# A change to a kernel

A Trainium2 kernel in Tile. Each change is traced through the code before it is run; then its result is given, and at the end why.

## The inputs

From the reference program:

~~~python
kernel_name = 'mk_conv_seq_d4_conv_nchw192_85d34d'
~~~

The reference program's inputs, by name, type and shape:

~~~text
x: float32 [4, 192, 56, 56]
L0_conv_bn_gamma: float32 [192]
L0_conv_bn_beta: float32 [192]
L0_conv_qkv_w: float32 [576, 192]
L0_conv_qkv_b: float32 [576]
L0_conv_dm_w: float32 [49, 64, 7, 7]
L0_conv_dm_b: float32 [49]
L0_conv_rel_bias: float32 [49, 6]
L0_conv_proj_w: float32 [192, 192]
L0_conv_proj_b: float32 [192]
L0_conv_c1_w: float32 [768, 192]
L0_conv_c1_b: float32 [768]
L0_conv_c2_w: float32 [192, 768]
L0_conv_c2_b: float32 [192]
L1_conv_wg1: float32 [32, 192]
L1_conv_bn2_g: float32 [32]
L1_conv_bn2_b: float32 [32]
L1_conv_bn2_m: float32 [32]
L1_conv_bn2_v: float32 [32]
L1_conv_wg2: float32 [32, 32]
L1_conv_bg2: float32 [32]
L1_conv_beta: float32 [1]
L1_conv_w1d: float32 [192, 192, 3]
L1_conv_b1d: float32 [192]
L1_conv_bn1_g: float32 [192]
L1_conv_bn1_b: float32 [192]
L1_conv_bn1_m: float32 [192]
L1_conv_bn1_v: float32 [192]
L2_conv_n1g: float32 [192]
L2_conv_n1b: float32 [192]
L2_conv_qkv_w: float32 [576, 192]
L2_conv_qkv_b: float32 [576]
L2_conv_temp: float32 [6, 1, 1]
L2_conv_rpb: float32 [225, 6]
L2_conv_proj_w: float32 [192, 192]
L2_conv_proj_b: float32 [192]
L2_conv_hft_w: float32 [192, 1, 3, 3]
L2_conv_hft_b: float32 [192]
L2_conv_n2g: float32 [192]
L2_conv_n2b: float32 [192]
L2_conv_fc1_w: float32 [768, 192]
L2_conv_fc1_b: float32 [768]
L2_conv_sgn_g: float32 [384]
L2_conv_sgn_b: float32 [384]
L2_conv_sg_w: float32 [384, 1, 3, 3]
L2_conv_sg_b: float32 [384]
L2_conv_fc2_w: float32 [192, 384]
L2_conv_fc2_b: float32 [192]
L3_conv_ln_w: float32 [192]
L3_conv_ln_b: float32 [192]
L3_conv_in_proj_w: float32 [384, 192]
L3_conv_conv_w: float32 [192, 1, 3, 3]
L3_conv_conv_b: float32 [192]
L3_conv_x_proj_w: float32 [4, 20, 192]
L3_conv_dt_proj_w: float32 [4, 192, 12]
L3_conv_dt_proj_b: float32 [4, 192]
L3_conv_A_log: float32 [4, 192, 4]
L3_conv_Ds: float32 [4, 192]
L3_conv_out_norm_w: float32 [192]
L3_conv_out_norm_b: float32 [192]
L3_conv_out_proj_w: float32 [192, 192]
~~~

## The kernel

This version passes the check below. Parts that the changes do not touch are left out, as marked.

~~~python
from contextlib import ExitStack
import numpy as np
import concourse.bacc as bacc
import concourse.bass as bass
import concourse.tile as tile
from concourse import mybir
from concourse.bass_utils import run_bass_kernel_spmd
from concourse.masks import make_identity
F32 = mybir.dt.float32
AF = mybir.ActivationFunctionType
ALU = mybir.AluOpType
AX = mybir.AxisListType
PSUM = bass.MemoryType.PSUM
DRAM = bass.MemoryType.DRAM
B, C, H, W = 4, 192, 56, 56
HW = H * W
HALF = 96
CH = 448
NCHUNK = HW // CH
EPS = 1e-5
HEADS, HD, WIN = 6, 32, 7
# ... lines 22 to 26 left out
WS, STRIDE, PADW = 8, 6, 62
NS, DTR, SCH = 4, 12, 784
NSC = HW // SCH
class Pack:
    def __init__(self, p):
        self.p, self.parts, self.at, self.n = p, [], {}, 0
# ... lines 33 to 37 left out
        self.at[name] = (self.n, a.shape)
# ... lines 39 to 64 left out
def pack_layer01(i):
# ... lines 66 to 88 left out
    conv = np.zeros((2, 64, 4, WIN, 2, K49), np.float32)
# ... lines 90 to 114 left out
def pack_layer2(i):
# ... lines 116 to 132 left out
    bias = g("rpb")[idx]
    p128.add("bias", np.tile(bias.transpose(0, 2, 1), (2, 1, 1)))
# ... lines 135 to 147 left out
    for at in (0, 32):
# ... lines 149 to 161 left out
    tiles = {}
# ... lines 163 to 168 left out
def pixels(ap):
    return ap.rearrange("(h p) n -> p h n", p=HALF)
def bcast(ap, axis, n):
    a = ap.unsqueeze(axis)
    shape = list(a.shape)
    shape[axis] = n
    return a.to_broadcast(shape)
def rows2(ap, w=W):
    return ap.rearrange("p (y x) -> p y x", x=w)
class Norm:
    def __init__(self, nc, pool, parts, groups):
# ... lines 180 to 182 left out
        self.eps = pool.tile([parts, 1], F32, name=f"eps_{parts}_{groups}")
        nc.vector.memset(self.eps, EPS)
    def __call__(self, work, psum, tag, src, out):
# ... lines 186 to 189 left out
        mean = psum.tile([P, CH], F32, name="ln_mean", tag=tag)
# ... lines 191 to 195 left out
        sq = work.tile([P, G, CH], F32, name="ln_sq", tag="ln_sq")
        nc.scalar.activation(sq, xc, AF.Square)
        var = psum.tile([P, CH], F32, name="ln_var", tag=tag)
        for k in range(G):
            nc.tensor.matmul(var, self.ones, sq[:, k], start=(k == 0), stop=(k == G - 1))
        rstd = work.tile([P, CH], F32, name="ln_rstd", tag="ln_rstd")
        nc.scalar.activation(rstd, var, AF.Sqrt, bias=self.eps)
        nc.vector.reciprocal(rstd, rstd)
        for k in range(G):
            nc.vector.tensor_mul(out[:, k], like(xc[:, k]), like(rstd))
def dwconv3(nc, dst, pad, w, b):
    for t in range(9):
        src = pad[:, t // 3 : t // 3 + H, t % 3 : t % 3 + W]
        if t == 0:
            nc.vector.tensor_scalar(dst, src, w[:, 0:1], b, ALU.mult, ALU.add)
        else:
            nc.vector.scalar_tensor_tensor(dst, src, w[:, t : t + 1], dst, ALU.mult, ALU.add)
def zero_border(nc, pad):
    n = H + 2
    nc.gpsimd.memset(pad[:, 0:1, :], 0.0)
    nc.gpsimd.memset(pad[:, n - 1 : n, :], 0.0)
    nc.gpsimd.memset(pad[:, 1 : n - 1, 0:1], 0.0)
    nc.gpsimd.memset(pad[:, 1 : n - 1, n - 1 : n], 0.0)
def layers01(tc, x_in, packs, aps, dst):
    nc = tc.nc
    with ExitStack() as ctx:
        const = ctx.enter_context(tc.tile_pool(name="a_const", bufs=1))
        dram = ctx.enter_context(tc.tile_pool(name="a_dram", bufs=1, space=DRAM))
# ... lines 224 to 228 left out
        with tc.tile_pool(name="a_stat", bufs=2) as sp:
            stats = sp.tile([HALF, 2, B * NCHUNK, nc.vector.BN_STATS_DIM], F32, name="stats", bufs=1)
            for b in range(B):
                xs = sp.tile([HALF, 2, HW], F32, name="xs")
                nc.sync.dma_start(xs, pixels(x_in[b]))
                for h in range(2):
                    for c in range(NCHUNK):
                        nc.vector.bn_stats(stats[:, h, b * NCHUNK + c, :], xs[:, h, c * CH : (c + 1) * CH])
# ... lines 237 to 255 left out
        with tc.tile_pool(name="a_ps0", bufs=1, space=PSUM) as ps0, tc.tile_pool(name="a_sb0", bufs=1) as sb0:
# ... lines 257 to 270 left out
            nc.vector.tensor_copy(bnr, bcast(bn_c, 2, 112))
# ... lines 272 to 298 left out
        with tc.tile_pool(name="a_zero", bufs=1) as zp:
# ... lines 300 to 304 left out
        xp = ctx.enter_context(tc.tile_pool(name="a_x", bufs=2))
        p1 = ctx.enter_context(tc.tile_pool(name="a_1", bufs=1))
        p2 = ctx.enter_context(tc.tile_pool(name="a_2", bufs=2))
        ps_conv = ctx.enter_context(tc.tile_pool(name="a_psc", bufs=2, space=PSUM))
        ps_t = ctx.enter_context(tc.tile_pool(name="a_pst", bufs=2, space=PSUM))
        ps_mm = ctx.enter_context(tc.tile_pool(name="a_psm", bufs=2, space=PSUM))
        ps_acc = ctx.enter_context(tc.tile_pool(name="a_psa", bufs=2, space=PSUM))
# ... lines 312 to 314 left out
        def begin(b):
            x = xp.tile([HALF, 2, HW], F32, name="x")
            nc.sync.dma_start(x, pixels(x_in[b]))
            xr = x.rearrange("p h (a y x) -> p h a y x", a=2, x=W)
            for c in range(7):
                xpc = p2.tile([HALF, 2, 4, 2, W], F32, name="xpc", tag="xpc")
                for h in range(2):
                    nc.scalar.copy(xpc[:, h].rearrange("p i a x -> p a i x"), xr[:, h, :, 4 * c : 4 * c + 4, :])
                vt = p2.tile([112, NG, 4, 64], F32, name="vt", tag="vt")
                for j in range(2):
                    pv = ps_mm.tile([112, 2, C], F32, name="pv", tag="mm")
                    for i in range(2):
                        for h in range(2):
                            nc.tensor.matmul(
                                pv[:, i],
                                xpc[:, h, 2 * j + i].rearrange("p a x -> p (a x)"),
                                w["a96.wv"][:, h],
                                start=(h == 0),
                                stop=(h == 1),
                            )
                    nc.vector.tensor_add(
                        vt[:, :, 2 * j : 2 * j + 2, :].rearrange("p g i c -> p i g c"),
                        pv.rearrange("p i (g c) -> p i g c", c=64),
                        bcast(v_bias, 1, 2).rearrange("p i (g c) -> p i g c", c=64),
                    )
                for a in range(2):
                    y0 = 3 + 28 * a + 4 * c
                    nc.sync.dma_start(
                        vmem[b % 2][:, 3 : 3 + W, y0 : y0 + 4, :].rearrange("g x y c -> x g (y c)"),
                        vt[56 * a : 56 * a + 56].rearrange("p g i c -> p g (i c)"),
                    )
            return x
        def logits(x, hd, attn, rsum, slot):
            q = qk_in[hd % 2]
            xr = x.rearrange("p h (i r x) -> p h i r x", r=2, x=W)
            for c in range(4):
                pq = ps_mm.tile([128, 7, W], F32, name="pqk", tag="mm")
# ... lines 352 to 360 left out
                for r in range(2):
                    i0 = 7 * c + 2 - r
                    s = slice(64 * r, 64 * r + 64)
                    nc.scalar.activation(
                        q[s, i0 : i0 + 7, 3 : 3 + W],
                        pq[s],
                        AF.Identity,
                        bias=qk_bias[s, hd : hd + 1],
                        scale=qk_scale[s],
                    )
            s98 = p2.tile([98, 14, 2, W], F32, name="s98", tag="s98")
            for c in range(4):
                pc = ps_conv.tile([98, 7, W], F32, name="pc")
                for m in range(4):
                    for dx in range(WIN):
                        t = m * WIN + dx
                        nc.tensor.matmul(
                            pc,
                            w["a128.conv"][:, t, :],
# ... lines 380 to 383 left out
                y0 = 7 * (c % 2)
                nc.scalar.activation(
                    s98[:, y0 : y0 + 7, c // 2, :], pc, AF.Identity, bias=rel_bias[:, hd : hd + 1]
                )
            for y0, n in ((0, 5), (5, 5), (10, 4)):
                pt = ps_t.tile([112, 5, 98], F32, name="pt")
                for i in range(n):
                    nc.tensor.transpose(
                        pt[:, i, :], s98[:, y0 + i].rearrange("p a x -> p (a x)"), ident[:98, :98]
                    )
                v = pt[:, :n, :].rearrange("p i (r k) -> p (i r) k", k=K49)
                mx = p2.tile([112, 10], F32, name="mx", tag="mx")
                nc.vector.tensor_reduce(mx[:, : 2 * n], v, AX.X, ALU.max)
                nc.vector.tensor_sub(attn[:, slot, 2 * y0 : 2 * (y0 + n), :], v, bcast(mx[:, : 2 * n], 2, K49))
            nc.scalar.activation(attn[:, slot], attn[:, slot], AF.Exp)
            nc.vector.tensor_reduce(rsum[:, slot], attn[:, slot], AX.X, ALU.add)
            nc.vector.reciprocal(rsum[:, slot], rsum[:, slot])
        def aggregate(b, g, attn, o, dxs):
            og = o[:, :, 64 * g : 64 * g + 64].rearrange("p y (h c) -> p y h c", c=HD)
            for dx in dxs:
# ... lines 404 to 409 left out
                for dy in range(WIN):
                    k = dy * WIN + dx
                    vv = v[:, dy : dy + 28, :].rearrange("p y (h c) -> p y h c", c=HD)
                    wt = bcast(attn[:, :, :, k].rearrange("p h y -> p y h"), 3, HD)
# ... lines 414 to 419 left out
        def normalize(g, rsum, o):
            og = o[:, :, 64 * g : 64 * g + 64].rearrange("p y (h c) -> p y h c", c=HD)
            nc.vector.tensor_mul(og, og, bcast(rsum.rearrange("p h y -> p y h"), 3, HD))
        def mlp(x, o):
            xr = x.rearrange("p h (a n) -> p h a n", a=2)
            for c in range(7):
                px = slice(4 * c * W, 4 * (c + 1) * W)
                ot = p2.tile([HALF, 2, 2, 4, W], F32, name="ot", tag="xpc")
                for h in range(2):
                    pt = ps_mm.tile([HALF, 4, 2, W], F32, name="pot", tag="mm")
                    for i in range(4):
                        nc.tensor.transpose(
                            pt[:, i].rearrange("p a x -> p (a x)"),
# ... lines 433 to 435 left out
                    nc.scalar.copy(ot[:, h].rearrange("p a i x -> p i a x"), pt)
                for h in range(2):
                    pp = ps_mm.tile([HALF, 2, CH // 2], F32, name="pp", tag="mm")
                    for k in range(2):
                        nc.tensor.matmul(
                            pp,
# ... lines 442 to 446 left out
                    nc.vector.scalar_tensor_tensor(
                        xr[:, h, :, px], pp, w["a96.proj_b"][:, h : h + 1], xr[:, h, :, px], ALU.add, ALU.add
                    )
                acc = [ps_acc.tile([HALF, 2, CH // 2], F32, name="pacc", tag="acc") for _ in range(2)]
                for m in range(6):
                    ph = ps_mm.tile([128, 2, CH // 2], F32, name="ph", tag="mm")
                    for k in range(2):
                        nc.tensor.matmul(
                            ph,
                            w["a96.c1T"][:, k, 128 * m : 128 * m + 128],
                            xr[:, k, :, px],
# ... lines 458 to 460 left out
                    hm = p2.tile([128, 2, CH // 2], F32, name="hm", tag="hm")
                    nc.scalar.activation(hm, ph, AF.Gelu, bias=w["a128.c1_b"][:, m : m + 1])
# ... lines 463 to 470 left out
                for h in range(2):
                    nc.vector.scalar_tensor_tensor(
                        xr[:, h, :, px], acc[h], w["a96.c2_b"][:, h : h + 1], xr[:, h, :, px], ALU.add, ALU.add
                    )
        def filters(x):
            gs = p1.tile([32, NCHUNK], F32, name="gs")
            for c in range(NCHUNK):
                pg = ps_mm.tile([32, CH], F32, name="pg", tag="mm")
                for h in range(2):
                    nc.tensor.matmul(
                        pg, w["a96.wg1T"][:, h], x[:, h, c * CH : (c + 1) * CH], start=(h == 0), stop=(h == 1)
                    )
                junk = p2.tile([32, CH], F32, name="junk", tag="hm")
                nc.scalar.activation(junk, pg, AF.Relu, bias=t2, scale=s2, accum_out=gs[:, c : c + 1])
# ... lines 485 to 487 left out
            px = ps_mm.tile([32, 1], F32, name="pxg", tag="mm")
            nc.tensor.matmul(px, w["a32.wg2T"], xg, start=True, stop=True)
            xt = p1.tile([32, 1], F32, name="xt")
            nc.scalar.activation(xt, px, AF.Tanh, bias=w["a32.bg2"])
# ... lines 492 to 494 left out
            psum_s = ps_mm.tile([32, 1], F32, name="pxs", tag="mm")
# ... lines 496 to 503 left out
            plo = ps_mm.tile([HALF, 32], F32, name="plo", tag="mm")
# ... lines 505 to 507 left out
            phi = ps_mm.tile([HALF, 32], F32, name="phi", tag="mm")
# ... lines 509 to 511 left out
            for h in range(2):
# ... lines 513 to 518 left out
                mm = p1.tile([HALF, 1], F32, name="m_max", tag="m_max")
                nc.vector.tensor_reduce(mm, mr, AX.X, ALU.max)
                nc.vector.scalar_tensor_tensor(m, mr, mm, m, ALU.is_equal, ALU.mult)
                pt = ps_mm.tile([32, HALF], F32, name="p_oh", tag="mm")
                nc.tensor.transpose(pt, m, ident[:HALF, :HALF])
                mt = p1.tile([32, HALF], F32, name="m_t", tag="m_t")
                nc.vector.tensor_copy(mt, pt)
                pf = ps_mm.tile([HALF, DCT * DCT], F32, name="p_f", tag="mm")
                nc.tensor.matmul(pf, mt, w["a32.basis"], start=True, stop=True)
                nc.vector.tensor_copy(filt[:, h], pf)
        def gate(b, x):
            yv = p1.tile([HALF, 2], F32, name="yv")
            for h in range(2):
                r1 = p1.tile([HALF, H * DCT], F32, name="pool_x")
                nc.vector.tensor_reduce(r1, x[:, h].rearrange("p (n i) -> p n i", i=H // DCT), AX.X, ALU.add)
                r2 = p1.tile([HALF, DCT * DCT], F32, name="pool_y")
                nc.vector.tensor_reduce(
                    r2.rearrange("p (a b) -> p a b", b=DCT),
                    r1.rearrange("p (a i b) -> p a b i", i=H // DCT, b=DCT),
# ... lines 538 to 544 left out
            py = ps_mm.tile([HALF, 2], F32, name="py", tag="mm")
# ... lines 546 to 557 left out
            for h in range(2):
                nc.scalar.activation(x[:, h], x[:, h], AF.Copy, scale=sc[:, h : h + 1])
            nc.sync.dma_start(pixels(dst[b]), x)
        units = [(b, g) for b in range(B) for g in range(NG)]
        xs, tiles = {}, {}
        def prepare(u, slot):
            b, g = units[u]
            if slot == 0:
                if g == 0:
                    xs[b] = begin(b)
# ... lines 568 to 575 left out
        for u, (b, g) in enumerate(units):
            if g == 0:
                o = p1.tile([112, 28, C], F32, name="o", tag="o")
            attn, rsum = tiles.pop(u)
# ... lines 580 to 586 left out
            if g == NG - 1:
                x = xs.pop(b)
# ... lines 589 to 592 left out
def strided(ap, step, n):
    return bass.AP(ap.tensor, ap.offset, [list(ap.ap[0]), [step, n]] + [list(d) for d in ap.ap[1:]])
def layer2(tc, src, packs, aps, dst):
    nc = tc.nc
    with ExitStack() as ctx:
        const = ctx.enter_context(tc.tile_pool(name="b_const", bufs=1))
# ... lines 599 to 605 left out
        with tc.tile_pool(name="b_ps0", bufs=1, space=PSUM) as ps0:
# ... lines 607 to 631 left out
        pp = ctx.enter_context(tc.tile_pool(name="b_p", bufs=1))
        for b in range(B):
            p = pp.tile([HALF, 2, HW], F32, name="p", tag="p")
            with ExitStack() as stage:
                l2_attention(nc, tc, stage, w, ident, ones, norm, src[b], p)
            with ExitStack() as stage:
                l2_mlp(nc, tc, stage, w, norm, norm_z, src[b], p, dst[b])
def l2_attention(nc, tc, stage, w, ident, ones, norm, src, p):
    p1 = stage.enter_context(tc.tile_pool(name="b_a1", bufs=1))
    p2 = stage.enter_context(tc.tile_pool(name="b_a2", bufs=2))
    ps = stage.enter_context(tc.tile_pool(name="b_aps", bufs=3, space=PSUM))
    ps1 = stage.enter_context(tc.tile_pool(name="b_aps1", bufs=1, space=PSUM))
    xn = p1.tile([97, 2, PADW, PADW], F32, name="xn")
    for k in range(2):
        nc.gpsimd.memset(xn[:, k], 0.0)
    nc.gpsimd.memset(xn[HALF:97, 0, 3 : 3 + H, 3 : 3 + W], 1.0)
# ... lines 648 to 650 left out
    for c in range(NCHUNK):
        xl = p2.tile([HALF, 2, 8, W], F32, name="xl", tag="xl")
        nc.sync.dma_start(xl.rearrange("p h y x -> p h (y x)"), pixels(src)[:, :, c * CH : (c + 1) * CH])
        norm(p2, ps, "mm", xl, xn[:HALF, :, 3 + 8 * c : 11 + 8 * c, 3 : 3 + W])
    def project(quads):
        nq = len(quads)
        xw = p2.tile([97, 2, 2, 4, 64], F32, name="xw", tag="xw")
        at = 0
        while at < nq:
            wy, t = divmod(quads[at], 5)
            n = min(nq - at, 5 - t)
            for k in range(2):
                for g in range(2):
                    y, x = STRIDE * (wy + 5 * g), STRIDE * 2 * t
                    nc.gpsimd.tensor_copy(
                        xw[:, k, g, 2 * at : 2 * (at + n)].rearrange("p w (y x) -> p w y x", x=WS),
                        strided(xn[:, k, y : y + WS, x : x + WS], STRIDE, 2 * n),
                    )
            at += n
        q, kk = (p2.tile([HALF, 2, 2, 4, 64], F32, name=n, tag=n) for n in ("q", "k"))
        for h in range(2):
            for wn, t in (("wq", q), ("wk", kk)):
                pq = ps.tile([HALF, 2, 4, 64], F32, name="pq", tag="mm")
# ... lines 674 to 682 left out
                if wn == "wq":
                    nc.scalar.activation(
                        t[:, h, :, : 2 * nq], pq[:, :, : 2 * nq], AF.Copy, scale=w["b96.temp"][:, h : h + 1]
                    )
                else:
                    nc.scalar.copy(t[:, h, :, : 2 * nq], pq[:, :, : 2 * nq])
        v = p2.tile([128, 2, 2, C], F32, name="v", tag="v")
        for i in range(nq):
            pv = ps.tile([128, 2, C], F32, name="pv", tag="mm")
# ... lines 692 to 703 left out
    def softmax(nq, q, kk, h):
        s = ps1.tile([128, 3, 512], F32, name="s", tag="s")
        for hd in range(3):
            c = slice(32 * hd, 32 * hd + 32)
# ... lines 708 to 718 left out
        nc.vector.tensor_add(
            ev,
            s[:, :, : 128 * nq].rearrange("p h (i j) -> p h i j", j=64),
            bcast(w["b128.bias"][:, 3 * h : 3 * h + 3], 2, 2 * nq),
# ... lines 723 to 725 left out
        nc.vector.tensor_sub(ev, ev, bcast(mx[:, :, : 2 * nq], 3, 64))
        nc.scalar.activation(ev, ev, AF.Exp)
        return e
    def values(quads, v, e, h):
        nq = len(quads)
        et = p2.tile([128, 2, 3, 128], F32, name="et", tag="et")
        for i in range(nq):
            pt = ps.tile([128, 3, 128], F32, name="pt", tag="mm")
            for hd in range(3):
                nc.tensor.transpose(
                    pt[:, hd], e[:, hd, 2 * i : 2 * i + 2].rearrange("p w j -> p (w j)"), ident
                )
            nc.scalar.copy(et[:, i], pt)
        for wx in range(2):
            r = slice(64 * wx, 64 * wx + 64)
            os = ps1.tile([HALF, 2, 2, 2, 64], F32, name=f"os{wx}", tag=f"os{wx}")
            for hd in range(3):
                c = slice(32 * hd, 32 * hd + 32)
# ... lines 744 to 761 left out
    before = None
    for q0 in range(0, 25, 2):
        quads = list(range(q0, min(q0 + 2, 25)))
        q, kk, v = project(quads)
        for h in range(2):
            e = softmax(len(quads), q, kk, h)
            if before is not None:
# ... lines 769 to 771 left out
    for h in range(2):
        o, s = (acc[:, h, j, 3 : 3 + H, 3 : 3 + W] for j in range(2))
        nc.vector.reciprocal(s, s)
        nc.vector.tensor_mul(o, o, s)
    for c in range(NCHUNK):
        for h in range(2):
            po = ps.tile([HALF, 8, W], F32, name="po", tag="mm")
            for k in range(2):
                nc.tensor.matmul(
                    po,
# ... lines 782 to 786 left out
            nc.scalar.activation(
                rows2(p[:, h, c * CH : (c + 1) * CH]), po, AF.Identity, bias=w["b96.proj_b"][:, h : h + 1]
            )
def l2_mlp(nc, tc, stage, w, norm, norm_z, src, p, dst):
    p1 = stage.enter_context(tc.tile_pool(name="b_m1", bufs=1))
    p2 = stage.enter_context(tc.tile_pool(name="b_m2", bufs=2))
    ps = stage.enter_context(tc.tile_pool(name="b_mps", bufs=6, space=PSUM))
    F = W + 2
    def chunk(c):
        return slice(c * CH, (c + 1) * CH)
# ... lines 797 to 806 left out
    def add_up(t, u, n):
        m = n // 2
        uv = bcast(u.rearrange("p (y x) -> p y x", x=m), 3, 2)
        for r in range(2):
            v = t.rearrange("p (y r x s) -> p y r x s", r=2, x=m, s=2)[:, :, r]
            nc.vector.tensor_add(v, v, uv)
# ... lines 813 to 819 left out
    pad = p1.tile([HALF, 2, F, F], F32, name="pad", tag="pad")
    sv = s2.rearrange("p (h y x) -> p h y x", h=2, x=W // 2)
    for h in range(2):
        zero_border(nc, pad[:, h])
        pv = p[:, h].rearrange("p (y r x s) -> p y r x s", r=2, x=W // 2, s=2)
        for r in range(2):
            nc.vector.tensor_sub(
                pad[:, h, 1 + r : 1 + H : 2, 1 : 1 + W].rearrange("p y (x s) -> p y x s", s=2),
                pv[:, :, r],
                bcast(sv[:, h], 3, 2),
            )
    gate = p1.tile([HALF, 2, HW], F32, name="gate", tag="big")
    for h in range(2):
        dwconv3(nc, rows2(gate[:, h]), pad[:, h], w["b96.hft_w"][:, h], w["b96.hft_b"][:, h : h + 1])
        nc.scalar.activation(gate[:, h], gate[:, h], AF.Sigmoid)
        nc.vector.tensor_mul(p[:, h], p[:, h], gate[:, h])
    xn = p1.tile([HALF, 2, HW], F32, name="xn2", tag="pad")
    for c in range(NCHUNK):
        xl = p2.tile([HALF, 2, CH], F32, name="xl2", tag="xl2")
        nc.sync.dma_start(xl, pixels(src)[:, :, chunk(c)])
        nc.gpsimd.tensor_add(p[:, :, chunk(c)], p[:, :, chunk(c)], xl)
        norm(p2, ps, "mm", p[:, :, chunk(c)], xn[:, :, chunk(c)])
    def fc1(m, c):
        pz = ps.tile([128, CH], F32, name="pz", tag="mm")
        for k in range(2):
            nc.tensor.matmul(
                pz,
                w["b96.fc1T"][:, k, 128 * m : 128 * m + 128],
                xn[:, k, chunk(c)],
# ... lines 849 to 851 left out
        return pz
# ... lines 853 to 855 left out
    for c in range(NCHUNK):
        for m in range(3):
            nc.scalar.activation(
                z2[:, m, 1 + 8 * c : 9 + 8 * c, 1 : 1 + W],
                rows2(fc1(3 + m, c)),
                AF.Gelu,
                bias=w["b128.fc1_b"][:, 3 + m : 4 + m],
            )
    for c in range(NCHUNK):
        zc = z2[:, :, 1 + 8 * c : 9 + 8 * c, 1 : 1 + W]
        norm_z(p2, ps, "mm", zc, zc)
        for m in range(3):
            nc.scalar.activation(
                zc[:, m],
                zc[:, m],
                AF.Identity,
                bias=w["b128.sgn_b"][:, m : m + 1],
                scale=w["b128.sgn_g"][:, m : m + 1],
            )
    g = p1.tile([128, 3, HW], F32, name="g", tag="big")
    for m in range(3):
        dwconv3(nc, rows2(g[:, m]), z2[:, m], w["b128.sg_w"][:, m], w["b128.sg_b"][:, m : m + 1])
    for c in range(NCHUNK):
        z1 = p2.tile([128, 3, CH], F32, name="z1", tag="ln_xc")
        for m in range(3):
            nc.scalar.activation(z1[:, m], fc1(m, c), AF.Gelu, bias=w["b128.fc1_b"][:, m : m + 1])
        nc.gpsimd.tensor_mul(z1, z1, g[:, :, chunk(c)])
        out = p2.tile([HALF, 2, CH], F32, name="out2", tag="xl2")
        for h in range(2):
            po = ps.tile([HALF, CH], F32, name="po2", tag="mm")
            for m in range(3):
                nc.tensor.matmul(
                    po, w["b128.fc2T"][:, m, HALF * h : HALF * h + HALF], z1[:, m], start=(m == 0), stop=(m == 2)
                )
            nc.vector.scalar_tensor_tensor(
                out[:, h], po, w["b96.fc2_b"][:, h : h + 1], p[:, h, chunk(c)], ALU.add, ALU.add
            )
        nc.sync.dma_start(pixels(dst)[:, :, chunk(c)], out)
def layer3(tc, src, packs, aps, dst):
    nc = tc.nc
    with ExitStack() as ctx:
        const = ctx.enter_context(tc.tile_pool(name="c_const", bufs=1))
        dram = ctx.enter_context(tc.tile_pool(name="c_dram", bufs=1, space=DRAM))
        w = load_packs(nc, const, packs, aps)
        inT = w["c96.inT"]
        in_b = const.tile([HALF, 4], F32, name="in_b")
        with tc.tile_pool(name="c_ps0", bufs=1, space=PSUM) as ps0:
            pb = ps0.tile([HALF, 4], F32, name="pb")
            for m in range(4):
                for k in range(2):
                    nc.tensor.matmul(
                        pb[:, m : m + 1],
                        inT[:, k, HALF * m : HALF * m + HALF],
                        w["c96.ln_b"][:, k : k + 1],
                        start=(k == 0),
                        stop=(k == 1),
                    )
            nc.vector.tensor_copy(in_b, pb)
        for k in range(2):
            nc.vector.tensor_scalar_mul(inT[:, k], inT[:, k], w["c96.ln_w"][:, k : k + 1])
        a_neg = const.tile([128, 4, 6], F32, name="a_neg")
        nc.scalar.activation(a_neg, w["c128.A_log"], AF.Exp)
        nc.vector.tensor_scalar_mul(a_neg, a_neg, -1.0)
        d_sum = const.tile([HALF, 2], F32, name="d_sum")
        nc.vector.tensor_reduce(d_sum, w["c96.Ds"], AX.X, ALU.add)
        ones = const.tile([HALF, HALF], F32, name="c_ones")
        nc.vector.memset(ones, 1.0 / C)
        eps = const.tile([HALF, 1], F32, name="c_eps")
        nc.vector.memset(eps, EPS)
        ident = const.tile([HALF, HALF], F32, name="c_ident")
        make_identity(nc, ident)
        diag = const.tile([HALF, 2, 9, HALF], F32, name="diag")
        for h in range(2):
            for t in range(9):
# ... lines 930 to 941 stand in the diff
        last = per.tile([128, 2, 6], F32, name="last")
        prods = [[dram.tile([40, HW], F32, name=f"prod{b}_{o}") for o in range(2)] for b in range(B)]
# ... lines 944 to 1071 stand in the diff
            for s in range(2)
            for o in range(2)
            for c in (range(NSC) if s == 0 else reversed(range(NSC)))
        ]
        loaded, sized = {}, {}
        def load(t):
            b, o, s, c = steps[t]
            px = slice(c * SCH, (c + 1) * SCH)
            m = prods[b][o]
            dr = p2.tile([64, SCH], F32, name="dr", tag="dr")
            for h in range(2):
                nc.sync.dma_start(dr[32 * h : 32 * h + DTR], m[20 * s : 20 * s + DTR, px])
            bc = []
            for i in range(2):
                r = 20 * s + DTR + NS * i
                v = p2.tile([128, SCH], F32, name=f"bc{i}", tag=f"bc{i}")
                nc.sync.dma_start(v, bcast(m[r : r + NS, px], 1, 32))
                bc.append(v)
            loaded[t] = (dr, *bc)
        def sizes(t):
            b, o, s, c = steps[t]
            px = slice(c * SCH, (c + 1) * SCH)
            dr, b_, c_ = loaded.pop(t)
            dts, dus = [], []
            k = o + 2 * s
            for h in range(2):
                dts.append(p2.tile([HALF, SCH], F32, name=f"dt{h}", tag=f"dt{h}"))
                dus.append(p2.tile([HALF, SCH], F32, name=f"du{h}", tag=f"du{h}"))
            for a in range(2):
                cols = slice(a * SC2, (a + 1) * SC2)
                pds = [ps.tile([HALF, SC2], F32, name="pd", tag="mm") for h in range(2)]
                for h in range(2):
                    nc.tensor.matmul(
                        pds[h],
                        w["c128.dtw"][32 * h : 32 * h + DTR, k, HALF * h : HALF * h + HALF],
                        dr[32 * h : 32 * h + DTR, cols],
                        start=True,
                        stop=True,
                    )
                for h in range(2):
                    nc.scalar.activation(dts[h][:, cols], pds[h], AF.Softplus, bias=w["c96.dt_b"][:, h, k : k + 1])
            exp_set()
            sized[t] = (dts, dus, b_, c_)
            def mul(h):
                u = us[b % 2]
                if o == 0:
                    nc.vector.tensor_mul(dus[h], dts[h], u[:, h, px])
                else:
                    uv = u[:, h].rearrange("p (y x) -> p x y", x=W)[:, px.start // H : px.stop // H]
                    nc.vector.tensor_mul(rows2(dus[h], H), rows2(dts[h], H), uv)
            return mul
        groups = [(t, h, j) for t in range(len(steps)) for h in range(2) for j in range(3)]
        reps = {}
        def rep(tiles, key, pool, tag):
            t, h, j = key
            r = slice(32 * j, 32 * j + 32)
            pr = pool.tile([128, 1024], F32, name=tag, tag=tag)
            for lo, hi in ((0, 512), (512, SCH)):
                yield nc.tensor.matmul(
                    pr[:, lo:hi], w["c96.rep"][r], tiles[h][r, lo:hi], start=True, stop=True
                )
            reps[tag, key] = pr[:, :SCH]
        def repeat(i):
            parts = []
            if i >= 0:
                parts.append(rep(sized[groups[i][0]][1], groups[i], ps_u, "rep_u"))
            if i + AHEAD < len(groups):
                key = groups[i + AHEAD]
                parts.append(rep(sized[key[0]][0], key, ps_d, "rep_d"))
            for _ in range(3):
                for p in parts:
                    next(p, None)
            if i + AHEAD < len(groups):
                t, h, j = key
                b, o, s, c = steps[t]
                da = p2.tile([128, SCH], F32, name="da", tag="da", bufs=AHEAD + 1)
                g = 3 * h + j
                k = o + 2 * s
                nc.scalar.activation(da, reps.pop(("rep_d", key)), AF.Exp, scale=a_neg[:, k, g : g + 1])
                reps["da", key] = da
        def add_y(t, h, hs):
            b, o, s, c = steps[t]
            px = slice(c * SCH, (c + 1) * SCH)
            u = us[b % 2]
            for a in range(2):
                py = ps.tile([HALF, SC2], F32, name="py", tag="mm")
                cols = slice(a * SC2, (a + 1) * SC2)
                for j in range(3):
                    nc.tensor.matmul(
                        py[32 * j : 32 * j + 32], w["c128.sum"], hs[j][:, cols], start=True, stop=True
                    )
                pa = slice(px.start + a * SC2, px.start + (a + 1) * SC2)
                if o == 0 and s == 0:
                    nc.vector.scalar_tensor_tensor(
                        y[:, h, pa], u[:, h, pa], d_sum[:, h : h + 1], py, ALU.mult, ALU.add
                    )
                elif o == 0:
                    nc.vector.tensor_add(y[:, h, pa], y[:, h, pa], py)
                else:
                    yv = y[:, h].rearrange("p (y x) -> p x y", x=W)[:, pa.start // H : pa.stop // H]
                    nc.vector.tensor_add(yv, yv, rows2(py, H))
        def run(gen, n=None):
            while n is None or n > 0:
                if next(gen, gen) is gen:
                    return
                if n is not None:
# ... lines 1178 to 1184 stand in the diff
                mul(h)
# ... lines 1186 to 1199 stand in the diff
                    load(t + 1)
                if (h, j) == (0, 2) and t + 1 < len(steps):
                    mul = sizes(t + 1)
                dts, dus, b_, c_ = sized[t]
                repeat(i)
# ... lines 1205 to 1212 stand in the diff
                head = c == (NSC - 1 if s else 0)
                nc.vector.tensor_tensor_scan(st[:, r], da[:, r], st[:, r], 0.0 if head else l0, ALU.mult, ALU.add)
                nc.gpsimd.tensor_copy(l1, st[:, 0:1] if s else st[:, SCH - 1 : SCH])
                nc.gpsimd.tensor_mul(st, st, c_)
                hs.append(st)
                if j == 2:
                    waiting.append((i + 2, t, h, hs))
                    hs = []
                while waiting and waiting[0][0] <= i:
                    add_y(*waiting.pop(0)[1:])
# ... lines 1223 to 1238 stand in the diff
        return nc.dram_tensor(name, shape, F32, kind="ExternalInput").ap()
    x = dram_in("x", [B, C, HW])
    aps = [{n: dram_in(n, [p.p, p.n]) for n, p in layer.items()} for layer in packs]
    aps[0].update({n: dram_in(n, list(a.shape)) for n, a in extra.items()})
    out = nc.dram_tensor("out", [B, C, HW], F32, kind="ExternalOutput").ap()
    with tile.TileContext(nc) as tc:
        with tc.tile_pool(name="between", bufs=1, space=DRAM) as dram:
            x1 = [dram.tile([C, HW], F32, name=f"x1_{b}") for b in range(B)]
            x2 = [dram.tile([C, HW], F32, name=f"x2_{b}") for b in range(B)]
            layers01(tc, [x[b] for b in range(B)], packs[0], aps[0], x1)
            layer2(tc, x1, packs[1], aps[1], x2)
            layer3(tc, x2, packs[2], aps[2], [out[b] for b in range(B)])
    return nc
def kernel(**inputs):
    x = np.asarray(inputs["x"])
    layer01, extra = pack_layer01(inputs)
    packs = [layer01, pack_layer2(inputs), pack_layer3(inputs)]
    arrays = {"x": np.ascontiguousarray(x.reshape(B, C, HW)), **extra}
    for layer in packs:
        arrays.update({n: p.array() for n, p in layer.items()})
    nc = build(packs, extra)
    res = run_bass_kernel_spmd(nc, [arrays], core_ids=[0])
    return np.asarray(res.results[0]["out"]).reshape(B, C, H, W)
~~~

## The check

Each version is built for the chip and then run in the instruction-level simulator with its race detector on. The run must end, and the outputs must be finite and agree with the reference within bounds. A version can fail by a data race, a semaphore race, a deadlock, NaN or inf, wrong values, a read of memory that it has not written, or a refusal by the build. The simulator fills memory that was never written with NaN and refuses most reads of bytes that still belong to an earlier tile. Tile gives a tile its slot at its first write; tiles of one tag take their slots in the order in which the code first writes them, while other ready work may be reordered; a deadlock over slots is found when the kernel is built.

## Change 1, to the kernel above

~~~diff
--- before.py
+++ after.py
@@ -930,12 +930,11 @@
                 nc.vector.tensor_scalar_mul(diag[:, h, t], ident, w["c96.conv_w"][:, h, t : t + 1])
         per = ctx.enter_context(tc.tile_pool(name="c_per", bufs=1))
         p2 = ctx.enter_context(tc.tile_pool(name="c_2", bufs=2))
-        ps = ctx.enter_context(tc.tile_pool(name="c_ps", bufs=4, space=PSUM))
+        ps = ctx.enter_context(tc.tile_pool(name="c_ps", bufs=3, space=PSUM))
+        ps_c = ctx.enter_context(tc.tile_pool(name="c_psc", bufs=1, space=PSUM))
         ps_u = ctx.enter_context(tc.tile_pool(name="c_psu", bufs=1, space=PSUM))
         ps_d = ctx.enter_context(tc.tile_pool(name="c_psd", bufs=1, space=PSUM))
         SC2 = SCH // 2
-        R7 = 7
-        CP = R7 * W
         AHEAD = 2
         us = [per.tile([HALF, 2, HW], F32, name=f"u{i}") for i in range(2)]
         y = per.tile([HALF, 2, HW], F32, name="y")
@@ -944,128 +943,145 @@
         zmem = [dram.tile([C, HW], F32, name=f"zmem{b}") for b in range(B)]
         def exp_set():
             nc.scalar.preload_act_table_set("natural_log_exp_and_others")
-        def layer_norm(x, out, n):
-            mean = ps.tile([HALF, 512], F32, name="ln_mean", tag="mm")[:, :n]
+        def layer_norm(x, out):
+            mean = ps.tile([HALF, CH], F32, name="ln_mean", tag="mm")
             for k in range(2):
                 nc.tensor.matmul(mean, ones, x[:, k], start=(k == 0), stop=(k == 1))
             nc.vector.tensor_sub(out, x, bcast(mean, 1, 2))
-            sq = p2.tile([HALF, 2, 504], F32, name="ln_sq", tag="sq", bufs=1)[:, :, :n]
+            sq = p2.tile([HALF, 2, CH], F32, name="ln_sq", tag="sq")
             nc.scalar.activation(sq, out, AF.Square)
             yield
-            var = ps.tile([HALF, 512], F32, name="ln_var", tag="mm")[:, :n]
+            var = ps.tile([HALF, CH], F32, name="ln_var", tag="mm")
             for k in range(2):
                 nc.tensor.matmul(var, ones, sq[:, k], start=(k == 0), stop=(k == 1))
-            rstd = p2.tile([HALF, 504], F32, name="ln_rstd", tag="rstd", bufs=1)[:, :n]
-            nc.scalar.activation(rstd, var, AF.Ln, bias=eps)
-            nc.scalar.activation(rstd, rstd, AF.Exp, scale=-0.5)
-            nc.vector.tensor_mul(out, out, bcast(rstd, 1, 2))
-        def begin(b):
+            nc.scalar.activation(var, var, AF.Ln, bias=eps)
+            nc.scalar.activation(var, var, AF.Exp, scale=-0.5)
+            nc.vector.tensor_mul(out, out, bcast(var, 1, 2))
+            yield
+        pads = {}
+        def begin(b, c):
             u = us[b % 2]
-            for c in range(H // R7):
-                y0, y1 = max(R7 * c - 1, 0), min(R7 * c + R7 + 1, H)
-                n = (y1 - y0) * W
-                at = y0 - (R7 * c - 1)
-                xl = p2.tile([HALF, 2, 504], F32, name="xl", tag="xl")[:, :, :n]
-                nc.sync.dma_start(xl, pixels(src[b])[:, :, y0 * W : y1 * W])
-                pad = p2.tile([HALF, 2, R7 + 2, W + 2], F32, name="pad3", tag="pad", bufs=1)
-                nc.gpsimd.memset(pad[:, :, :, 0 : W + 2 : W + 1], 0.0)
-                if c == 0:
-                    nc.gpsimd.memset(pad[:, :, 0], 0.0)
-                if y1 == H:
-                    nc.gpsimd.memset(pad[:, :, R7 + 1], 0.0)
+            xl = p2.tile([HALF, 2, CH], F32, name="xl", tag="xl")
+            nc.sync.dma_start(xl, pixels(src[b])[:, :, c * CH : (c + 1) * CH])
+            pad = p2.tile([HALF, 2, 11, W + 2], F32, name="pad3", tag="pad")
+            pads[b, c] = pad
+            nc.gpsimd.memset(pad[:, :, :, 0 : W + 2 : W + 1], 0.0)
+            if c == 0:
+                nc.gpsimd.memset(pad[:, :, 1], 0.0)
+            if c == NCHUNK - 1:
+                nc.gpsimd.memset(pad[:, :, 10], 0.0)
+            yield
+            xn = p2.tile([HALF, 2, CH], F32, name="xn3", tag="xn")
+            yield from layer_norm(xl, xn)
+            for m in range(2):
+                px = ps.tile([HALF, CH], F32, name="px", tag="mm")
+                for k in range(2):
+                    nc.tensor.matmul(
+                        px, inT[:, k, HALF * m : HALF * m + HALF], xn[:, k], start=(k == 0), stop=(k == 1)
+                    )
+                nc.scalar.activation(
+                    pad[:, m, 2:10, 1 : 1 + W], rows2(px), AF.Identity, bias=in_b[:, m : m + 1]
+                )
                 yield
-                xn = p2.tile([HALF, 2, 504], F32, name="xn3", tag="xn")[:, :, :n]
-                yield from layer_norm(xl, xn, n)
+            if c > 0:
+                nc.gpsimd.tensor_copy(pad[:, :, 0:2, 1 : 1 + W], pads.pop((b, c - 1))[:, :, 8:10, 1 : 1 + W])
+            y0, y1 = max(8 * c - 1, 0), 8 * c + (8 if c == NCHUNK - 1 else 7)
+            n = y1 - y0
+            at = y0 - (8 * c - 1)
+            px = slice(y0 * W, y1 * W)
+            zt = p2.tile([HALF, 2, CH], F32, name="zt", tag="zt")
+            for h in range(2):
+                pz = ps.tile([HALF, CH], F32, name="pz3", tag="mm")
+                for k in range(2):
+                    nc.tensor.matmul(
+                        pz,
+                        inT[:, k, HALF * (2 + h) : HALF * (3 + h)],
+                        xn[:, k],
+                        start=(k == 0),
+                        stop=(k == 1),
+                    )
+                nc.scalar.activation(zt[:, h], pz, AF.Identity, bias=in_b[:, 2 + h : 3 + h])
                 yield
-                for m in range(2):
-                    px = ps.tile([HALF, 512], F32, name="px", tag="mm")[:, :n]
-                    for k in range(2):
-                        nc.tensor.matmul(
-                            px, inT[:, k, HALF * m : HALF * m + HALF], xn[:, k], start=(k == 0), stop=(k == 1)
-                        )
-                    nc.scalar.activation(
-                        pad[:, m, at : at + y1 - y0, 1 : 1 + W], rows2(px), AF.Identity, bias=in_b[:, m : m + 1]
-                    )
+            for h in range(2):
+                pc = ps_c.tile([HALF, 512], F32, name="pconv", tag="conv")[:, : n * W]
+                for t in range(9):
+                    nc.tensor.matmul(
+                        rows2(pc),
+                        diag[:, h, t],
+                        pad[:, h, at + t // 3 : at + t // 3 + n, t % 3 : t % 3 + W],
+                        start=(t == 0),
+                        stop=(t == 8),
+                    )
+                    if t % 3 == 2 and t < 8:
+                        yield
+                nc.scalar.activation(u[:, h, px], pc, AF.Identity, bias=w["c96.conv_b"][:, h : h + 1])
                 yield
-                zo = (R7 * c - y0) * W
-                zt = p2.tile([HALF, 2, CP], F32, name="zt", tag="zt", bufs=1)
-                pc = []
-                for h in range(2):
-                    px = ps.tile([HALF, CP], F32, name="px", tag="mm")
-                    for k in range(2):
-                        nc.tensor.matmul(
-                            px,
-                            inT[:, k, HALF * (2 + h) : HALF * (3 + h)],
-                            xn[:, k, zo : zo + CP],
-                            start=(k == 0),
-                            stop=(k == 1),
-                        )
-                    nc.scalar.activation(zt[:, h], px, AF.Silu, bias=in_b[:, 2 + h : 3 + h])
-                for h in range(2):
-                    px = ps.tile([HALF, R7, W], F32, name="pconv", tag="mm")
-                    for t in range(9):
-                        nc.tensor.matmul(
-                            px,
-                            diag[:, h, t],
-                            pad[:, h, t // 3 : t // 3 + R7, t % 3 : t % 3 + W],
-                            start=(t == 0),
-                            stop=(t == 8),
-                        )
-                    nc.scalar.activation(
-                        rows2(u[:, h, c * CP : (c + 1) * CP]), px, AF.Silu, bias=w["c96.conv_b"][:, h : h + 1]
-                    )
-                exp_set()
-                nc.sync.dma_start(pixels(zmem[b])[:, :, c * CP : (c + 1) * CP], zt)
+            nc.scalar.activation(u[:, :, px], u[:, :, px], AF.Silu)
+            nc.scalar.activation(zt, zt, AF.Silu)
+            exp_set()
+            yield
+            nc.sync.dma_start(pixels(zmem[b])[:, :, c * CH : (c + 1) * CH], zt)
+            yield from product(b, 0, px, u[:, :, px])
+        def begin_columns(b, c):
+            uv = us[b % 2].rearrange("p h (y x) -> p h x y", x=W)[:, :, 8 * c : 8 * c + 8]
+            yield from product(b, 1, slice(c * CH, (c + 1) * CH), uv)
+        def product(b, o, px, u):
+            n = px.stop - px.start
+            pp = ps.tile([40, 512], F32, name="pxp", tag="mm")[:, :n]
+            for k in range(2):
+                nc.tensor.matmul(pp, w["c96.xpT"][:, k, o], u[:, k], start=(k == 0), stop=(k == 1))
+            t = p2.tile([40, 512], F32, name="pt", tag="pt")[:, :n]
+            nc.scalar.copy(t, pp)
+            yield
+            nc.sync.dma_start(prods[b][o][:, px], t)
+        def final(b, c):
+            px = slice(c * CH, (c + 1) * CH)
+            xl = p2.tile([HALF, 2, CH], F32, name="xl3", tag="xl")
+            nc.sync.dma_start(xl, pixels(src[b])[:, :, px])
+            sz = p2.tile([HALF, 2, CH], F32, name="sz", tag="zt")
+            nc.sync.dma_start(sz, pixels(zmem[b])[:, :, px])
+            yn = p2.tile([HALF, 2, CH], F32, name="yn", tag="xn")
+            yield from layer_norm(y[:, :, px], yn)
+            for h in range(2):
+                nc.scalar.activation(
+                    yn[:, h],
+                    yn[:, h],
+                    AF.Identity,
+                    bias=w["c96.out_norm_b"][:, h : h + 1],
+                    scale=w["c96.out_norm_w"][:, h : h + 1],
+                )
+            nc.gpsimd.tensor_mul(yn, yn, sz)
+            yield
+            for h in range(2):
+                po = ps.tile([HALF, CH], F32, name="po", tag="mm")
+                for k in range(2):
+                    nc.tensor.matmul(
+                        po,
+                        w["c96.outT"][:, k, HALF * h : HALF * h + HALF],
+                        yn[:, k],
+                        start=(k == 0),
+                        stop=(k == 1),
+                    )
+                nc.vector.tensor_add(xl[:, h], xl[:, h], po)
                 yield
-                product(b, 0, c)
-                yield
-            for c in range(W // R7):
-                product(b, 1, c)
-                yield
-        def product(b, o, c):
-            u = us[b % 2]
-            px = ps.tile([40, CP], F32, name="pxp", tag="mm")
-            for k in range(2):
-                if o == 0:
-                    v = u[:, k, c * CP : (c + 1) * CP]
-                else:
-                    v = u[:, k].rearrange("p (y x) -> p x y", x=W)[:, c * R7 : (c + 1) * R7]
-                nc.tensor.matmul(px, w["c96.xpT"][:, k, o], v, start=(k == 0), stop=(k == 1))
-            t = p2.tile([40, CP], F32, name="pt", tag="pt")
-            nc.scalar.copy(t, px)
-            nc.sync.dma_start(prods[b][o][:, c * CP : (c + 1) * CP], t)
-        def final(b):
-            for c in range(H // R7):
-                px = slice(c * CP, (c + 1) * CP)
-                xl = p2.tile([HALF, 2, 504], F32, name="xl3", tag="xl")[:, :, :CP]
-                nc.sync.dma_start(xl, pixels(src[b])[:, :, px])
-                sz = p2.tile([HALF, 2, CP], F32, name="sz", tag="sz", bufs=1)
-                nc.sync.dma_start(sz, pixels(zmem[b])[:, :, px])
-                yn = p2.tile([HALF, 2, 504], F32, name="yn", tag="xn")[:, :, :CP]
-                yield from layer_norm(y[:, :, px], yn, CP)
-                for h in range(2):
-                    nc.scalar.activation(
-                        yn[:, h],
-                        yn[:, h],
-                        AF.Identity,
-                        bias=w["c96.out_norm_b"][:, h : h + 1],
-                        scale=w["c96.out_norm_w"][:, h : h + 1],
-                    )
-                yield
-                nc.vector.tensor_mul(yn, yn, sz)
-                for h in range(2):
-                    po = ps.tile([HALF, CP], F32, name="po", tag="mm")
-                    for k in range(2):
-                        nc.tensor.matmul(
-                            po,
-                            w["c96.outT"][:, k, HALF * h : HALF * h + HALF],
-                            yn[:, k],
-                            start=(k == 0),
-                            stop=(k == 1),
-                        )
-                    nc.vector.tensor_add(xl[:, h], xl[:, h], po)
-                nc.sync.dma_start(pixels(dst[b])[:, :, px], xl)
-                yield
+            nc.sync.dma_start(pixels(dst[b])[:, :, px], xl)
+        def chain(gens, lag):
+            gens = list(gens)
+            active = []
+            while gens or active:
+                if gens and (not active or active[-1][1] >= lag):
+                    active.append([gens.pop(0), 0])
+                for g in list(active):
+                    if next(g[0], g) is g:
+                        active.remove(g)
+                    else:
+                        g[1] += 1
+                        yield
+        def begin_all(b, lag):
+            yield from chain((begin(b, c) for c in range(NCHUNK)), lag)
+            yield from chain((begin_columns(b, c) for c in range(NCHUNK)), lag)
+        def final_all(b, lag):
+            yield from chain((final(b, c) for c in range(NCHUNK)), lag)
         steps = [
             (b, o, s, c)
             for b in range(B)
@@ -1178,7 +1194,7 @@
                     n -= 1
         with tc.manual_schedule(engines={mybir.EngineType.PE, mybir.EngineType.Activation, mybir.EngineType.DVE, mybir.EngineType.Pool}):
             exp_set()
-            run(begin(0))
+            run(begin_all(0, 7))
             load(0)
             mul = sizes(0)
             for h in range(2):
@@ -1186,14 +1202,13 @@
             load(1)
             for i in range(-AHEAD, 0):
                 repeat(i)
-            ahead, behind, hs, waiting = iter(()), iter(()), [], []
+            ahead, behind, hs, waiting, quota = iter(()), iter(()), [], [], 0.0
             for i, key in enumerate(groups):
                 t, h, j = key
                 b, o, s, c = steps[t]
-                first = 6 * 4 * NSC * b
-                at = i - first
+                at = i - 6 * 4 * NSC * b
                 if at == 0:
-                    ahead = begin(b + 1) if b + 1 < B else iter(())
+                    ahead = begin_all(b + 1, 99) if b + 1 < B else iter(())
                 if (h, j) == (0, 0) and 0 < t < len(steps) - 1:
                     if steps[t + 1][0] != b:
                         run(ahead)
@@ -1205,8 +1220,7 @@
                 da = reps.pop(("da", key))
                 g = 3 * h + j
                 st = p2.tile([128, SCH], F32, name="st", tag="st", bufs=6)
-                ru = reps.pop(("rep_u", key))
-                nc.vector.tensor_mul(st, ru, b_)
+                nc.vector.tensor_mul(st, reps.pop(("rep_u", key)), b_)
                 r = slice(None, None, -1 if s else 1)
                 l0 = last[:, t % 2, g : g + 1]
                 l1 = last[:, (t + 1) % 2, g : g + 1]
@@ -1223,16 +1237,22 @@
                 if t + 1 < len(steps) and h == 1 and j < 2:
                     mul(j)
                 if at == 1 and b > 0:
-                    behind = final(b - 1)
-                if at > 0:
-                    run(behind, 3 if at < 4 else 1)
-                if at > 12:
-                    run(ahead, 1)
+                    behind = final_all(b - 1, 99)
+                if 0 < at < 4:
+                    run(behind, 4)
+                elif 4 <= at < 16:
+                    run(behind, 2)
+                else:
+                    run(behind)
+                    quota += 1.45
+                    while quota >= 1:
+                        run(ahead, 1)
+                        quota -= 1
                 if h == 1 and j == 2:
                     del sized[t]
             while waiting:
                 add_y(*waiting.pop(0)[1:])
-            run(final(B - 1))
+            run(final_all(B - 1, 3))
 def build(packs, extra):
     nc = bacc.Bacc("TRN2", target_bir_lowering=False, num_devices=1)
     def dram_in(name, shape):
~~~

### Trace

1. Hunks in order.
   - PSUM pools: `c_ps` goes from 4 to 3 buffers; `c_psc` is added with 1. `R7` and `CP` go.
   - `layer_norm` loses `n` and `rstd`. Ln and Exp now run in place on PSUM `var`, and `sq` has 2 slots.
   - `begin` becomes a per-chunk generator of 8 rows with an 11-row `pad`. It copies a halo from the previous pad, and the conv runs in tag `conv` with yields inside the group.
   - `product` and `final` also become per-chunk generators, and `begin_columns` is added. `sz` shares tag `zt`, `yn` shares `xn`, and `xl3` shares `xl`.
   - `chain`, `begin_all` and `final_all` are added.
   - The driver runs `begin_all(0, 7)`, and the main loop gets a quota. Its `else` arm also covers `at == 0`. The tail is `final_all(B - 1, 3)`.

2. PSUM space. `c_ps` takes 3 banks, `c_psc` 1 (512 fp32 = 2048 B), `rep_u` 2 and `rep_d` 2. That is 8 banks of 8. `c_ps0` closed before.

3. SBUF space, bytes per partition.
   - Tag changes: `sq` +3136, `rstd` -2016, `xl` -896, `pad` +6032, `xn` -896, `zt` +4032, `sz` -3136, `pt` +960. The net is +7216.
   - Printed tiles: `us` 50176, `y` 25088, `last` 48.
   - In `c_2`: `dr` 6272, `bc` 12544, `dt`/`du` 25088, `da` 9408, `st` 18816, and the chunk tags 7168\*4 + 10208 + 4096 = 42976. The pool comes to 115104.
   - Const tiles: about 7870, with `diag` 6912.
   - The packs are laid out in lines left out. The shapes used (`inT` 3072, `dtw` 3072, `outT` 1536, `xpT` 640, `rep` 512, small ones) suggest about 9300.
   - The sum is about 207600 against about 208 KiB. It fits, with little margin and one unseen term.

4. Halo indices. Row r sits at pad index r - 8c + 2.
   - c=0: y0=0, y1=7, n=7, `at`=1. The reads are indices 1..9, and index 1 is zeroed by `memset(pad[:, :, 1], 0.0)`.
   - c=3: y0=23, y1=31, n=8, `at`=0. The reads are indices 0..9, that is rows 22..31. Indices 0 and 1 come from the previous pad's 8:10, rows 22 and 23.
   - c=6: y0=47, y1=56, n=9. The reads are indices 0..10, and index 10 is zeroed when `c == NCHUNK - 1`. The width is 504 columns, inside one bank.
   - Columns 0 and 57 are zeroed over all 11 rows. The unwritten interiors (index 0 for c=0, index 10 for c<6) are never read. The output ranges 0..7, 7..15, ..., 47..56 tile the 56 rows exactly.

5. Shapes of `product`. The row case gives `u[:, k]` [96, n\*56] into `pp` [40, n\*56]. The column case gives [96, 8, 56] into 448 columns, and offset 448c equals x\*56 + y for x=8c. Every `u` row exists by then, because `begin_all` drains the first chain before the second.

6. Operand rules. `var` in PSUM is written by ScalarE as fp32, a 4-byte dtype, and `tensor_mul(out, out, bcast(var, 1, 2))` has only one PSUM input. The new Pool operations, the `pad` copy and `gpsimd.tensor_mul(yn, yn, sz)`, touch SBUF only. They stay within the same partitions, so no Q7 core reads another core's partitions.

7. Does the conv bank deadlock or mix groups under lag 7? The yields of `begin` are: memset 1, norm 2-3, px 4-5, pz 6-7, conv 8-13, silu 14, product 15. Chunk 1 starts at round 8. Chunk 0 convolves in rounds 8-13 and chunk 1 in rounds 15-20, so the single `conv` tile is never wanted while held. Other matmuls placed between the thirds of the group use other banks. The Trainium skill's PSUM page limits a `first_mm` clear to its own bank, so the accumulation survives.

8. Slots under lag 7.
   - `pad`: chunk 2 writes at round 15. Pad 0 is last read at round 13, by chunk 1's halo copy in its step 6.
   - `xn`: used in steps 2-7; chunk 2 needs it at round 16, and chunk 0 ended at round 7.
   - `zt`: chunk 2 needs it at round 20; chunk 0's DMA was issued in round 15.
   - Every `mm` tile is written and consumed within one segment, and `sizes` holds only two of the three.
   
   None of these waits points forward in program order.

9. Final under lag 3. Its yields are 5. Chunk 2 starts in round 7, and chunk 0's store was issued in round 6. `xl`, `zt` and `xn` with two slots suffice.

10. Is `y` overwritten before `final` reads it? The last `add_y` of batch b-1 is due at `at`=1 and stands before `behind` is created. `behind` gets 12 steps in `at` 1..3, which covers chunks 0, 1 and the norm of chunk 2, so y[0:1344] has been read. The first new write, y[:, 0, 0:784], comes at `at`=4. The next, 784:1568 at `at`=10, needs chunk 3, whose read is step 16 of the 24 done. At `at`=16, 36 calls have passed, enough for all 35 steps. The order holds.

11. `at == 0` falls into the `else` arm, so `ahead` moves before `behind` runs. The quota gives one step for b=1 (0.45 + 1.45), and two for b=2 (0.90 + 1.45 = 2.35). Then `ahead` pauses until `at`=16.
    - After one step it holds one `xl` and one `pad`. After two steps it holds one `xn`, one `sq` and one `pad`.
    - The seven finals run meanwhile at lag 99, one after another, each needing one slot of `xl`, `xn`, `sq` and `zt`.
    - With slots taken from a free pool at first write, each final reuses the other slot, whose last user was issued before it.
    - Under strict rotation the second final would need the held slot, and the release would lie behind it. Tile is described as allocating from the free pool, which closes this, though it is the tightest point.

12. Does `ahead` overwrite a live `us`? For b, `ahead` writes `us[(b+1)%2]` first at step 8 or later, past `at`=16. The late `add_y` of b-1 is at `at`=1. `prods` for b+1 is complete through `run(ahead)` before `load(t + 1)`, in a separate DRAM tile per batch.

13. Activation tables. `exp_set()` follows each Silu pair. The build puts a load before any activation that needs one, so a different interleaving affects time only.

14. Weighing. Indices, groups, `y` order and operands close. What remains is step 11's paused `begin`, resting on free-pool slots, and the SBUF sum of step 3. The riskiest new access is the halo read of the previous pad, closed by `pads.pop((b, c - 1))` at step 6, ahead of the next pad's memset. The forecast is a pass, with a slot deadlock as the main alternative.

Verdict before the run: it passes the check (chance of passing: 81 in 100).

### Result

The version passed the check. It also gave the right result on a Trainium2 chip.

## Why change 1 passed

A near version deadlocked:

~~~text
DeadlockException: Deadlock detected!
Tile xl_23263 (needed by I-23264, InstDMACopy from kernel.py::965) is waiting for a slot of tag 'xl' (without tag= or offset=, a tile's tag is its name) of pool 'c_2' (bufs=2); all of that tag's slots are held by xl_23129, xl_23133.
Tile pad3_23131 (needed by I-23132, InstMemset from kernel.py::968) is waiting for a slot of tag 'pad' of pool 'c_2' (bufs=2); all of that tag's slots are held by pad3_22997, pad3_23002.
Tile pconv_23069 (needed by I-23070, InstMatmult from kernel.py::1008) is waiting for a slot of tag 'conv' of pool 'c_psc' (bufs=1); all of that tag's slots are held by pconv_23065.
[cut]
~~~

From that version to this one (the hunks that bear on the fault; 3 others are left out):

~~~diff
--- before.py
+++ after.py
@@ -1066,22 +1066,21 @@
                 yield
             nc.sync.dma_start(pixels(dst[b])[:, :, px], xl)
-        def chain(gens, depth):
+        def chain(gens, lag):
             gens = list(gens)
             active = []
             while gens or active:
-                while gens and len(active) < depth:
-                    active.append(gens.pop(0))
-                    if len(active) > 1:
-                        break
+                if gens and (not active or active[-1][1] >= lag):
+                    active.append([gens.pop(0), 0])
                 for g in list(active):
-                    if next(g, g) is g:
+                    if next(g[0], g) is g:
                         active.remove(g)
                     else:
+                        g[1] += 1
                         yield
-        def begin_all(b, depth):
-            yield from chain((begin(b, c) for c in range(NCHUNK)), depth)
-            yield from chain((begin_columns(b, c) for c in range(NCHUNK)), depth)
-        def final_all(b, depth):
-            yield from chain((final(b, c) for c in range(NCHUNK)), depth)
+        def begin_all(b, lag):
+            yield from chain((begin(b, c) for c in range(NCHUNK)), lag)
+            yield from chain((begin_columns(b, c) for c in range(NCHUNK)), lag)
+        def final_all(b, lag):
+            yield from chain((final(b, c) for c in range(NCHUNK)), lag)
         steps = [
             (b, o, s, c)
@@ -1196,5 +1195,5 @@
         with tc.manual_schedule(engines={mybir.EngineType.PE, mybir.EngineType.Activation, mybir.EngineType.DVE, mybir.EngineType.Pool}):
             exp_set()
-            run(begin_all(0, 2))
+            run(begin_all(0, 7))
             load(0)
             mul = sizes(0)
~~~

The easiest place to break is the single `conv` slot of `c_psc`. `begin` yields after t=2 and t=5, so the tile stays held across rounds of `chain`, until the Identity activation reads it. `if gens and (not active or active[-1][1] >= lag)` with `begin_all(0, 7)` keeps chunks seven rounds apart: chunk 0 convolves in rounds 8 to 13, chunk 1 in 15 to 20. The ahead chains use 99, so one chunk ends before the next begins.

The near version's `len(active) < depth` with depth 2 admits two chunks in the first round, and they advance in lockstep. Chunk 0 takes `pconv_23065` and issues three matmuls. Chunk 1 then asks for `pconv_23069` at I-23070, and the ids fit exactly three instructions between. On PE, whose order `manual_schedule` covers, that waiting matmul stands before the ones that would finish chunk 0's group and free the slot. The message gives the wait and its holder. That the later `xl` and `pad` waits follow from this cycle is likely, since the message is cut. The rule comes from the message and the code: when all of a tag's slots are held, at least one of their releases must not lie behind the request on the same ordered engine, nor depend on work that lies behind it there.

The trace in hindsight. The forecast was right. Step 7 decided it, with rounds 8-13 and 15-20, which recount correctly.

One slip, in step 10: "The next, 784:1568 at `at`=10". The next new write is y[:, 1, 0:784] at `at`=7. Eighteen behind steps have been issued by then, so chunks 0 and 1 have been read and the conclusion holds.

Step 3's pack sizes rested on left-out lines; the build's acceptance settles the space. Step 11 left slot rotation partly open; the pass settles that the paused `begin` does not deadlock with the finals. The chip result was right as well.

To carry over. When generators that yield inside a PSUM accumulation group are interleaved on an ordered engine, count by hand the rounds in which each holds a single-slot tag, and check that the start lag keeps those intervals apart.
